# A change to a kernel

A Trainium2 kernel in raw Bass. Each change is traced through the code before it is run; then its result is given, and at the end why.

## The inputs

From the reference program:

~~~python
kernel_name = 'mk_recurrent_d1_jaxref_r4_507147'
_drawn_inputs = setup_inputs
def setup_inputs(seed: int=0):
    np.random.seed(seed)
    _w = jnp.asarray
    def _L0_attn_setup():
        import jax, jax.numpy as jnp
        import numpy as np
        import math
        NUM_RFS = 256
        DIM = 256
        OUT_DIM = 256
        B, S = (4, 512)
        def _rfs(xw, ab, AB, gs):
            dot_products = jnp.einsum('...d,rd->...r', xw, ab[:, None] * gs)
            correction = (0.5 * jnp.sum(xw * xw, axis=-1))[..., None] * (ab * ab)
            return 1.0 / math.sqrt(NUM_RFS) * AB * jnp.exp(dot_products - correction)
        key = jax.random.key(seed)
        k1, k2, k3, k4 = jax.random.split(key, 4)
        x = jax.random.normal(k1, (B, S, DIM), dtype=jnp.float32) * 0.03
        input_weights = jax.random.normal(k2, (OUT_DIM, DIM), dtype=jnp.float32) * 0.03
        xis = jax.random.uniform(k3, (NUM_RFS,), dtype=jnp.float32) * 0.5
        proj_matrix = jax.random.normal(k4, (NUM_RFS, DIM), dtype=jnp.float32)
        return {'x': x, 'input_weights': input_weights, 'xis': xis, 'proj_matrix': proj_matrix}
    _L0_attn_in = _L0_attn_setup()
    def _L0_ffn_setup():
        import jax, jax.numpy as jnp
        import numpy as np
        D_IN, D_HID = (256, 1024)
        def _ternary(key, shape):
            return jax.random.randint(key, shape, -1, 2).astype(jnp.float32)
        def _tlin(x, w, s):
            return jnp.einsum('bsi,oi->bso', x, w) * s
        key = jax.random.key(seed)
        ks = jax.random.split(key, 12)
        inv = lambda fan: 1.0 / np.sqrt(fan).astype(np.float32)
        return {'x': jax.random.normal(ks[0], (4, 512, D_IN), dtype=jnp.float32), 'w1_w': _ternary(ks[1], (D_HID, D_IN)), 'w1_s': jax.random.uniform(ks[2], (D_HID,), dtype=jnp.float32) * inv(D_IN), 'w2_w': _ternary(ks[3], (D_HID, D_IN)), 'w2_s': jax.random.uniform(ks[4], (D_HID,), dtype=jnp.float32) * inv(D_IN), 'h1_w': _ternary(ks[5], (D_HID, D_HID)), 'h1_s': jax.random.uniform(ks[6], (D_HID,), dtype=jnp.float32) * inv(D_HID), 'h2_w': _ternary(ks[7], (D_HID, D_HID)), 'h2_s': jax.random.uniform(ks[8], (D_HID,), dtype=jnp.float32) * inv(D_HID), 'w3_w': _ternary(ks[9], (D_IN, D_HID)), 'w3_s': jax.random.uniform(ks[10], (D_IN,), dtype=jnp.float32) * inv(D_HID)}
    _L0_ffn_in = _L0_ffn_setup()
    _d = {'L0_attn_x': _L0_attn_in['x'], 'L0_attn_input_weights': _L0_attn_in['input_weights'], 'L0_attn_xis': _L0_attn_in['xis'], 'L0_attn_proj_matrix': _L0_attn_in['proj_matrix'], 'L0_ffn_w1_w': _L0_ffn_in['w1_w'], 'L0_ffn_w1_s': _L0_ffn_in['w1_s'], 'L0_ffn_w2_w': _L0_ffn_in['w2_w'], 'L0_ffn_w2_s': _L0_ffn_in['w2_s'], 'L0_ffn_h1_w': _L0_ffn_in['h1_w'], 'L0_ffn_h1_s': _L0_ffn_in['h1_s'], 'L0_ffn_h2_w': _L0_ffn_in['h2_w'], 'L0_ffn_h2_s': _L0_ffn_in['h2_s'], 'L0_ffn_w3_w': _L0_ffn_in['w3_w'], 'L0_ffn_w3_s': _L0_ffn_in['w3_s']}
    _x0 = _d['L0_attn_x']
    _d['L0_attn_x'] = jax.random.normal(jax.random.fold_in(jax.random.key(seed), 1), (8, 1024, 256), dtype=_x0.dtype)
    del _x0
    return _d
def setup_inputs(seed=0):
    import zlib
    import numpy as np
    out = dict(_drawn_inputs(seed))
    spreads = {}
    factors = {}
    for name, (base, spread) in spreads.items():
        noise = np.random.default_rng([zlib.crc32(name.encode()), seed]).standard_normal(out[name].shape)
        drawn = base * np.exp(spread * noise) if base else spread * noise
        out[name] = jnp.asarray(drawn.astype(out[name].dtype))
    for name, factor in factors.items():
        out[name] = (out[name] * factor).astype(out[name].dtype)
    return out
~~~

## The kernel

This version passes the check below. Lines that stand in the diff are not repeated here, as marked.

~~~python
from contextlib import ExitStack
import concourse.bass as bass
from concourse import mybir
P = 128
D = 256
H = 1024
R = 256
T = 512
NB = T // P
KD = D // P
KH = H // P
RSQRT_SEED = float(0x5F3759DF)
ALU = mybir.AluOpType
ACT = mybir.ActivationFunctionType
F32 = mybir.dt.float32
F32R = mybir.dt.float32r
I32 = mybir.dt.int32
FF, DOT, H1, H2, USES = 0, 8, 10, 18, 26
NSTAGE = 3
PAIRS = [(2, 3), (6, 7), (0, 1)]
BANK_DOT = (6, 7)
BANK_XT = (6, 7)
BANK_Y = (0, 1)
# ... lines 24 to 29 stand in the diff
    out = [("w1", k) for k in range(KD)] + [("w2", k) for k in range(KD)]
    out += [("h1", k) for k in range(KH)] + [("h2", k) for k in range(KH)]
    out += [("w3", k) for k in range(0, KH, 4)]
    return out
def build(nc, x, win, proj, cols_in, w3s_in, wT, out):
    NT = x.shape[0] // T
    chunks = layer_chunks()
    n_of = {name: sum(c[0] == name for c in chunks) for name in ("w1", "w2", "h1", "h2", "w3")}
    cover = [n_of["w1"] + n_of["w2"], n_of["h1"], n_of["h2"] + n_of["w3"]]
    upto = [cover[0], cover[0] + cover[1], sum(cover)]
    with ExitStack() as ctx:
        def sb(name, shape, dt=F32):
            return ctx.enter_context(nc.sbuf_tensor(name, shape, dt))
        def sem(name):
            return ctx.enter_context(nc.semaphore(name))
        W = {
            "w1": sb("w1", [P, KD, H], F32R), "w2": sb("w2", [P, KD, H], F32R),
            "h1": sb("h1", [P, KH, H], F32R), "h2": sb("h2", [P, KH, H], F32R),
# ... lines 48 to 67 stand in the diff
        ones = sb("ones", [P, 1])
        ck = sb("ck", [P, 32])
        ckr = sb("ckr", [P, 3])
        flags = sb("flags", [1, 3], I32)
        st = sb("st", [P, NB, 6])
# ... lines 73 to 110 stand in the diff
        lay = ("ff", "h1", "h2", "w3")
        g_raw = {n: [sem(f"g_raw_{n}{i}") for i in range(2)] for n in lay}
        g_lo = {n: sem("g_lo_" + n) for n in lay}
        p_us = {n: sem("p_us_" + n) for n in lay}
# ... lines 115 to 128 stand in the diff
        block = ctx.enter_context(nc.Block())
        def chunk_dst(i):
            name, k = chunks[i]
            if name == "w3":
                return W[name][:, k:k + 4, :].rearrange("p a b -> p (a b)")
# ... lines 134 to 156 stand in the diff
            def store(t):
                for j in range(2):
                    sp.wait_ge(v_o, 2 * t + j + 1)
                    sp.dma_start(o_t[t][:, 2 * j:2 * j + 2, :], res[:, 2 * j:2 * j + 2, :]).then_inc(s_out, 16)
            for t in range(NT):
                if t:
                    store(t - 1)
                    sp.wait_ge(s_out, 32 * t)
                sp.dma_start(res[:, :, :], x_t[t]).then_inc(s_res, 16)
                if t + 2 < NT:
                    load_x(t + 2)
            store(NT - 1)
            sp.wait_ge(s_out, 32 * NT)
        @block.gpsimd
# ... lines 171 to 180 stand in the diff
                n0 = t * len(pieces)
                def fetch(c):
                    if n0 + c >= 2:
                        pool.wait_ge(g_lo[name], n0 + c - 1)
                    src = pieces[c][0]
                    slot = piece[:, c % 2, :].rearrange("p (a b) -> p a b", a=src.shape[1])
                    pool.dma_start(slot, src).then_inc(g_raw[name][c % 2], 16)
                fetch(0)
                for c, (_, rounded) in enumerate(pieces):
                    if c + 1 < len(pieces):
                        fetch(c + 1)
                    pool.wait_ge(g_raw[name][c % 2], 16 * ((n0 + c) // 2 + 1))
                    if n0 + c >= 2:
                        pool.wait_ge(p_us[name], n0 + c - 1)
                    a = rounded.shape[1]
                    slot = piece[:, c % 2, :].rearrange("p (a b) -> p a b", a=a)
                    dst = lo[:, c % 2, :].rearrange("p (a b) -> p a b", a=a)
                    pool.tensor_tensor(dst, slot, rounded.bitcast(F32), ALU.subtract).then_inc(g_lo[name], 1)
            def pieces_of(name, m):
                blk = slice(m * P, (m + 1) * P)
                return [(w_kpm[name][:, k:k + 2, blk], W[name][:, k:k + 2, blk])
                        for k in range(0, w_kpm[name].shape[1], 2)]
            pieces = {n: [q for m in range(KH) for q in pieces_of(n, m)] for n in ("h1", "h2")}
            pieces["ff"] = [q for m in range(KH) for n in ("w1", "w2") for q in pieces_of(n, m)]
            pieces["w3"] = [(w_kpm["w3"][:, k:k + 1, :], W["w3"][:, k:k + 1, :])
                            for b in range(NB) for k in range(KH)]
            def load_flag(n):
                pool.wait_ge(v_fl, n + 1)
                return pool.value_load(flags[0:1, n:n + 1])
            rounds = {}
            for t in range(NT + 1):
                if t == 0:
                    rounds[0] = load_flag(0)
                if t < NT:
                    with pool.If(rounds[0] > 0):
                        if t:
                            pool.wait_ge(p_st, USES * t)
                        stream("ff", t, pieces["ff"])
                if t:
                    with pool.If(rounds[2] > 0):
                        pool.wait_ge(p_st, USES * t + (DOT if t < NT else 0))
                        stream("w3", t - 1, pieces["w3"])
                if t == NT:
                    break
                if t == 0:
                    rounds[1] = load_flag(1)
                with pool.If(rounds[1] > 0):
                    pool.wait_ge(p_st, USES * t + H1)
                    stream("h1", t, pieces["h1"])
                if t == 0:
                    rounds[2] = load_flag(2)
                with pool.If(rounds[2] > 0):
                    pool.wait_ge(p_st, USES * t + H2)
                    stream("h2", t, pieces["h2"])
        @block.tensor
        def _(pe):
            def transposes(dst, src, blk):
# ... lines 238 to 272 stand in the diff
                for name, c, piece_terms in more:
                    pe.wait_ge(g_lo[name], c + 1)
                    for stat, mov in piece_terms:
                        mm = pe.matmul(dst, stat, mov, start=False, stop=False)
                    mm.then_inc(p_us[name], 1)
                return pe.matmul(dst, *terms[-1], start=False, stop=True)
            def gated(t, general):
                for m in range(KH):
                    i = USES * t + FF + m
                    if m == 0 and t:
                        pe.wait_ge(a_st, USES * (t - 1) + H2 + 6)
                    elif m == 2:
# ... lines 285 to 291 stand in the diff
                    for n, name in enumerate(("w1", "w2")):
                        c = 2 * m + n
                        terms = [(W[name][:, k, blk], xT[:, k, xh, :]) for k in range(KD) for xh in range(2)]
                        more = [("ff", 2 * KH * t + c, [(lo[:, c % 2, k * P:(k + 1) * P], xT[:, k, xh, :])
                                                         for k in range(KD) for xh in range(2)])] if general else []
                        last = group(ps[:, PAIRS[m % 3][n], :], terms, more)
                    last.then_inc(p_st, 1)
            def hidden(t, layer, general):
                name, base = (("h1", H1), ("h2", H2))[layer]
                act = buf(t, layer)
                for m in range(KH):
                    i = USES * t + base + m
                    if m >= 4 or layer == 1:
                        pe.wait_ge(a_st, i - 3)
                    elif m == 0:
                        pe.wait_ge(v_b, KH * t + 7)
                    elif m >= 2 and t:
                        pe.wait_ge(v_y, 2 * (t - 1) + m - 1)
                    blk = slice(m * P, (m + 1) * P)
                    terms = [(W[name][:, k, blk], act[:, k, h, :]) for k in range(KH) for h in range(2)]
                    more = []
                    if general:
                        for kc in range(KH // 2):
                            more.append((name, 4 * KH * t + 4 * m + kc,
                                         [(lo[:, kc % 2, q * P:(q + 1) * P], act[:, 2 * kc + q, h, :])
                                          for q in range(2) for h in range(2)]))
                    if m == 0:
                        before = USES * t + (FF if layer == 0 else H1)
                        pe.wait_ge(v_st, before + KH)
                    group(ps[:, hidden_bank(m), :], terms, more).then_inc(p_st, 1)
            def down(t, general):
                act = buf(t, 2)
                for b in range(NB):
                    if b == 0:
                        pe.wait_ge(v_st, USES * (t + 1))
                        if t + 1 < NT:
                            pe.wait_ge(v_b, KH * (t + 1) + 6)
                    tok = slice(b * P, (b + 1) * P)
                    terms = [(act[:, k, h, tok], W["w3"][:, k, :]) for k in range(KH) for h in range(2)]
                    more = [("w3", NB * KH * t + KH * b + k, [(act[:, k, h, tok], lo[:, k % 2, :]) for h in range(2)])
                            for k in range(KH)] if general else []
                    last = group(ps[:, BANK_Y[b // 2], (b % 2) * D:(b % 2 + 1) * D], terms, more)
                    if b % 2:
                        last.then_inc(p_y, 1)
            def mix(t):
                for b in range(NB):
                    if b == 0:
                        pe.wait_ge(v_st, USES * t + DOT + 2)
                        if t == 0:
                            pe.wait_ge(v_fl, 3)
                            pe.wait_ge(v_wt, 2)
# ... lines 343 to 349 stand in the diff
                    if b % 2:
                        last.then_inc(p_s, 1)
            def either(flag, layer):
                with pe.If(flag > 0):
# ... lines 354 to 379 stand in the diff
                if t:
# ... lines 381 to 386 stand in the diff
                if t == 0:
                    flag_sum(1)
                    rounds[1] = load_flag(1)
                either(rounds[1], lambda general: hidden(t, 0, general))
                if t == 0:
                    flag_sum(2)
                if t + 1 < NT:
                    turn_x(t + 1)
                mix(t)
# ... lines 396 to 422 stand in the diff
                        if t == 0:
                            take(TAKE[FF][m])
                        to_stage(USES * t + FF + m, PAIRS[m % 3][0], ACT.Silu, scale_col(0, m))
                if t:
                    for j in range(2):
                        act.wait_ge(v_y, 2 * (t - 1) + j + 1)
# ... lines 429 to 441 stand in the diff
            def link(ins):
                chained[0] += 1
                ins.then_inc(v_c, 1)
                dve.wait_ge(v_c, chained[0])
            at = iter(range(len(chunks)))
# ... lines 447 to 453 stand in the diff
                        n = upto.index(i + 1)
                        dve.wait_ge(v_ck, i + 1)
                        dve.reduce_sum(ckr[:, n:n + 1], ck[:, upto[n] - cover[n]:upto[n]],
                                       mybir.AxisListType.X).then_inc(v_ckr, 1)
                        waiting.append(n)
            waiting = []
# ... lines 460 to 477 stand in the diff
                link(dve.bn_stats(st[:, b, :], xin[:, b, :]))
                return dve.bn_aggr(mv[:, b, :], st[:, b, :])
            def rstd():
                var, y, u = sm[:, 0, :], sm[:, 1, :], sm[:, 2, :]
# ... lines 482 to 500 stand in the diff
                    if n == 3:
# ... lines 502 to 552 stand in the diff
                        i = USES * t + FF + m
                        if t == 0:
                            take(TAKE[FF][m])
                        full = stage[:, i % NSTAGE, :]
                        dve.wait_ge(a_st, i + 1)
                        dve.scalar_tensor_tensor(out=full, in0=ps[:, PAIRS[m % 3][1], :], scalar=scale_col(1, m),
                                                 in1=full, op0=ALU.mult, op1=ALU.mult).then_inc(v_b, 1)
                        dve.wait_ge(v_b, KH * t + m + 1)
# ... lines 561 to 581 stand in the diff
                    split(F[:, r, 0, :], F[:, r, 1, :], stage[:, i % NSTAGE, :]).then_inc(v_st, 1)
                if t == 0:
                    give_flag()
                for layer, base in ((0, H1), (1, H2)):
                    for m in range(KH):
# ... lines 587 to 592 stand in the diff
                        if layer == 0 and m < 7 and t + 1 < NT:
                            part(t + 1, m)
                    if layer == 0:
                        if t == 0:
                            give_flag()
                        if t + 1 < NT:
                            turned(t + 1)
def kernel(**inputs):
    import numpy as np
    import concourse.bacc as bacc
    from concourse.bass_utils import run_bass_kernel_spmd as run
    a = {k.removeprefix("L0_"): np.asarray(v) for k, v in inputs.items()}
    x = a["attn_x"]
    def by_partition(v):
        return v.reshape(-1, P).T
    arrays = {
        "in_x": x.reshape(-1, D),
        "in_win": a["attn_input_weights"],
        "in_proj": a["attn_proj_matrix"],
        "in_cols": np.concatenate([by_partition(a[n]) for n in
                                   ("ffn_w1_s", "ffn_w2_s", "ffn_h1_s", "ffn_h2_s", "attn_xis")], axis=1),
        "in_w3s": np.broadcast_to(a["ffn_w3_s"], (P, D)),
    }
    for n in ("w1", "w2", "h1", "h2", "w3"):
        arrays["in_" + n] = a[f"ffn_{n}_w"].T
    arrays = {k: np.ascontiguousarray(v) for k, v in arrays.items()}
    nc = bacc.Bacc("TRN2", target_bir_lowering=False, num_devices=1)
    t = {k: nc.dram_tensor(k, v.shape, mybir.dt.from_np(v.dtype), kind="ExternalInput").ap()
         for k, v in arrays.items()}
    out = nc.dram_tensor("out_0", arrays["in_x"].shape, F32, kind="ExternalOutput").ap()
    build(nc, t["in_x"], t["in_win"], t["in_proj"], t["in_cols"], t["in_w3s"],
          {n: t["in_" + n] for n in ("w1", "w2", "h1", "h2", "w3")}, out)
    r = run(nc, [arrays], core_ids=[0])
    return r.results[0]["out_0"].reshape(x.shape)
~~~

## The check

Each version is built for the chip and then run in the instruction-level simulator with its race detector on. The run must end, and the outputs must be finite and agree with the reference within bounds. A version can fail by a data race, a semaphore race, a deadlock, NaN or inf, wrong values, a read of memory that it has not written, or a refusal by the build. The simulator fills memory that was never written with NaN and refuses most reads of bytes that still belong to an earlier tile.

## Change 1, to the kernel above

~~~diff
--- before.py
+++ after.py
@@ -24,6 +24,10 @@
 BANK_S = (4, 5)
 BANK_Q = 5
 BANK_FLAG = 4
+BANK_PT = 1
+BANK_WT = 0
+BANK_QW = 4
+BANK_DW = 4
 def hidden_bank(m):
     return (m + 2) % 4
 def layer_chunks():
@@ -48,20 +52,21 @@
             "w3": sb("w3", [P, KH, D], F32R),
         }
         PT = sb("PT", [P, 2, KD, R], F32R)
-        C4 = sb("C4", [P, R], F32R)
         WS = sb("WS", [P, 2, KD, D], F32R)
-        A = [sb("bufA", [P, KH, 2, T], F32R), sb("bufB", [P, KH, 2, T], F32R)]
+        with nc.sbuf_tensor("land", [P, KH, 1024], F32) as land:
+            pass
+        bufB = sb("bufB", [P, KH, 2, T], F32R)
+        A = [sb("bufA", [P, KH, 2, T], F32R), bufB]
         xT = sb("xT", [P, KD, 2, T], F32R)
         F = sb("F", [P, KD, 2, T], F32R)
-        qrow = sb("qrow", [P, T], F32R)
+        qrow = sb("qrow", [P, T])
         stage = sb("stage", [P, NSTAGE, T])
         xin = sb("xin", [P, NB, D])
         res = sb("res", [P, NB, D])
         yt = sb("yt", [P, 2, T])
-        raw = sb("raw", [P, 1024])
         piece = sb("piece", [P, 2, 256])
         lo = sb("lo", [P, 2, 256], F32R)
-        Q4 = sb("Q4", [P, 4 * (NB - 1) + P])
+        QB = sb("QB", [P, NB, P])
         cols = sb("cols", [P, 34])
         w3s = sb("w3s", [P, D])
         ident = sb("ident", [P, P])
@@ -73,38 +78,49 @@
         mv = sb("mv", [P, NB, 2])
         sm = sb("sm", [P, 4, NB])
         ss = sb("ss", [P, NB])
-        small = sb("small", [P, 8])
+        ssw = sb("ssw", [P, KD])
+        ab2 = sb("ab2", [P, KD])
+        amp = sb("amp", [P, 3, KD])
         ps = ctx.enter_context(nc.psum_tensor("ps", [P, 8, T], F32))
         s_par = sem("s_par")
         s_pj = sem("s_pj")
+        s_w3s = sem("s_w3s")
         s_wi = sem("s_wi")
         s_x = sem("s_x")
         s_res = sem("s_res")
         s_out = sem("s_out")
         g_cst = sem("g_cst")
-        p_tp = sem("p_tp")
+        p_pw = sem("p_pw")
+        p_qw = sem("p_qw")
         p_fl = sem("p_fl")
         p_dw = sem("p_dw")
         p_xT = sem("p_xT")
+        p_q = sem("p_q")
         p_st = sem("p_st")
         p_y = sem("p_y")
         p_s = sem("p_s")
         a_ck = sem("a_ck")
         a_ab = sem("a_ab")
+        a_pj = sem("a_pj")
+        a_sqw = sem("a_sqw")
+        a_sq = sem("a_sq")
         a_ew = sem("a_ew")
         a_st = sem("a_st")
         a_y = sem("a_y")
         v_c = sem("v_c")
         v_ck = sem("v_ck")
-        v_pj = sem("v_pj")
-        v_q4 = sem("v_q4")
+        v_qw = sem("v_qw")
         v_pt = sem("v_pt")
+        v_dw = sem("v_dw")
         v_wt = sem("v_wt")
         v_ckr = sem("v_ckr")
         v_fl = sem("v_fl")
         v_xn = sem("v_xn")
+        v_qb = sem("v_qb")
+        v_qr = sem("v_qr")
         v_xT = sem("v_xT")
         v_b = sem("v_b")
+        v_e = sem("v_e")
         v_st = sem("v_st")
         v_y = sem("v_y")
         v_o = sem("v_o")
@@ -115,14 +131,23 @@
         def scale_col(layer, m):
             return cols[:, 8 * layer + m:8 * layer + m + 1]
         xis = cols[:, 32:34]
-        q4 = Q4[:, 0:4 * NB].rearrange("p (b c) -> p b c", c=4)
         def buf(t, layer):
             return A[(3 * t + layer) % 2]
-        slots = [raw[:, :], res[:, :, :].rearrange("p a b -> p (a b)"), yt[:, :, :].rearrange("p a b -> p (a b)")]
-        NS = len(slots)
+        NS = KH + 2
+        flat = [v[:, :, :].rearrange("p a b -> p (a b)") for v in (res, yt)]
+        slots = [land[:, k, :] for k in range(KH)] + flat
         s_ck = [sem(f"s_ck{i}") for i in range(NS)]
-        pj = slots[1].rearrange("p (a b) -> p a b", a=4)[:, 0:2, :]
-        wi = slots[2].rearrange("p (a b) -> p a b", a=4)[:, 0:2, :]
+        slot_of = [0, 1, 2, 3, 4, 5, 6, 7, 0, 1, 2, 3, 4, 5, 6, 7, 8, 9, 4, 5, 6, 7]
+        assert len(slot_of) == len(chunks)
+        def landed(i):
+            return s_ck[slot_of[i]], 16 * slot_of[:i + 1].count(slot_of[i])
+        def in_slot_before(i):
+            return max((j for j in range(i) if slot_of[j] == slot_of[i]), default=None)
+        pj = slots[8].rearrange("p (a b) -> p a b", a=4)[:, 0:2, :]
+        wi = slots[9].rearrange("p (a b) -> p a b", a=4)[:, 0:2, :]
+        QBw = slots[9][:, 2 * D:3 * D].rearrange("p (a b) -> p a b", a=2)
+        qw = slots[9][:, 3 * D:4 * D]
+        WF = wi
         w_kpm = {n: w.rearrange("(k p) m -> p k m", p=P) for n, w in wT.items()}
         x_t = x.rearrange("(t p b) d -> t p b d", p=P, b=NB)
         o_t = out.rearrange("(t p b) d -> t p b d", p=P, b=NB)
@@ -134,23 +159,26 @@
             return W[name][:, k, :]
         @block.sync
         def _(sp):
+            sp.dma_start(xin[:, :, :], x_t[0]).then_inc(s_x, 16)
             sp.dma_start(cols[:, :], cols_in).then_inc(s_par, 16)
             sp.dma_start(pj[:, :, :], proj.rearrange("(a p) d -> p a d", p=P)).then_inc(s_pj, 16)
             sp.dma_start(wi[:, :, :], win.rearrange("(a p) d -> p a d", p=P)).then_inc(s_wi, 16)
-            sp.dma_start(xin[:, :, :], x_t[0]).then_inc(s_x, 16)
-            sp.dma_start(w3s[:, :], w3s_in).then_inc(s_par, 16)
             def load_x(t):
                 sp.wait_ge(p_xT, t)
+                sp.wait_ge(a_sq, NB * t)
                 sp.dma_start(xin[:, :, :], x_t[t]).then_inc(s_x, 16)
             for i, (name, k) in enumerate(chunks):
-                if i == 1:
-                    sp.wait_ge(p_tp, 2)
-                    sp.wait_ge(v_q4, 1)
-                if i >= NS:
-                    sp.wait_ge(v_ck, i - NS + 1)
+                if slot_of[i] == 8:
+                    sp.wait_ge(p_pw, 2)
+                    sp.wait_ge(a_sqw, 2)
+                    sp.wait_ge(v_wt, 2)
+                if in_slot_before(i) is not None:
+                    sp.wait_ge(v_ck, in_slot_before(i) + 1)
                 n = 4 if name == "w3" else 1
-                sp.dma_start(slots[i % NS].rearrange("p (a b) -> p a b", a=n),
-                             w_kpm[name][:, k:k + n, :]).then_inc(s_ck[i % NS], 16)
+                sp.dma_start(slots[slot_of[i]].rearrange("p (a b) -> p a b", a=n),
+                             w_kpm[name][:, k:k + n, :]).then_inc(landed(i)[0], 16)
+                if i + 1 == upto[0]:
+                    sp.dma_start(w3s[:, :], w3s_in).then_inc(s_w3s, 16)
                 if i + 1 == upto[1] and NT > 1:
                     load_x(1)
             sp.wait_ge(v_ck, len(chunks))
@@ -171,10 +199,7 @@
         def _(pool):
             pool.memset(ident[:, :], 0.0).then_inc(g_cst, 1)
             pool.memset(ones[:, :], 1.0).then_inc(g_cst, 1)
-            pool.memset(Q4[:, :], 0.0).then_inc(g_cst, 1)
-            pool.memset(C4[:, :].bitcast(F32), 0.0).then_inc(g_cst, 1)
-            pool.memset(qrow[:, :].bitcast(F32), 0.0).then_inc(g_cst, 1)
-            pool.wait_ge(g_cst, 5)
+            pool.wait_ge(g_cst, 2)
             pool.affine_select(out=ident[:, :], in_=ident[:, :], compare_op=ALU.not_equal, fill=1.0,
                                base=0, pattern=[[-1, P]], channel_multiplier=1).then_inc(g_cst, 1)
             def stream(name, t, pieces):
@@ -238,35 +263,29 @@
                 for b in range(src.shape[1]):
                     last = pe.transpose(dst[:, b * P:(b + 1) * P], src[:, b, blk * P:(blk + 1) * P], ident[:, :])
                 return last
-            def norm_rows():
-                for b in range(NB):
-                    last = pe.transpose(ps[:, BANK_Q, b * P:(b + 1) * P], Q4[:, 4 * b:4 * b + P], ident[:, :])
-                return last
             def load_flag(n):
                 pe.wait_ge(v_fl, n + 1)
                 return pe.value_load(flags[0:1, n:n + 1])
             def flag_sum(n):
                 pe.wait_ge(v_ckr, n + 1)
-                pe.matmul(ps[0:1, BANK_FLAG, n:n + 1], ckr[:, n:n + 1], ones[:, :],
+                if n:
+                    pe.wait_ge(v_dw, 2)
+                pe.matmul(ps[0:1, BANK_FLAG, D + n:D + n + 1], ckr[:, n:n + 1], ones[:, :],
                           start=True, stop=True).then_inc(p_fl, 1)
             def dot(dst, r, src, n):
-                first = True
-                for kd in range(KD):
-                    for wh in range(2):
-                        for xh in range(2):
-                            pe.matmul(dst, PT[:, wh, kd, r * P:(r + 1) * P], src[:, kd, xh, 0:n],
-                                      start=first, stop=False)
-                            first = False
-                return pe.matmul(dst, C4[:, r * P:(r + 1) * P], qrow[:, 0:n], start=False, stop=True)
+                return group(dst, [(PT[:, wh, kd, r * P:(r + 1) * P], src[:, kd, xh, 0:n])
+                                   for kd in range(KD) for wh in range(2) for xh in range(2)])
             def turn_x(t):
                 pe.wait_ge(v_xn, t + 1)
                 if t:
-                    pe.wait_ge(v_o, 2 * (t - 1))
                     pe.wait_ge(a_st, USES * (t - 1) + DOT + 2)
-                norm_rows()
                 for kd in range(KD):
                     last = transposes(ps[:, BANK_XT[kd], :], xin, kd)
                 last.then_inc(p_xT, 1)
+                pe.wait_ge(v_qb, t + 1)
+                if t:
+                    pe.wait_ge(v_o, 2 * (t - 1))
+                transposes(ps[:, BANK_Q, :], QB, 0).then_inc(p_q, 1)
             def group(dst, terms, more=()):
                 for n, (stat, mov) in enumerate(terms[:-1]):
                     pe.matmul(dst, stat, mov, start=(n == 0), stop=False)
@@ -285,7 +304,7 @@
                         if t:
                             pe.wait_ge(a_st, USES * t)
                         else:
-                            pe.wait_ge(a_ew, 2)
+                            pe.wait_ge(v_pt, 2)
                     elif m >= 3:
                         pe.wait_ge(v_b, KH * t + m - 2)
                     blk = slice(m * P, (m + 1) * P)
@@ -343,7 +362,7 @@
                         else:
                             pe.wait_ge(v_o, 2 * t)
                     if b == 2 and t + 1 < NT:
-                        pe.wait_ge(v_xT, 3 * (t + 1) + 1)
+                        pe.wait_ge(v_qr, t + 2)
                     tok = slice(b * P, (b + 1) * P)
                     terms = [(F[:, r, h, tok], WS[:, g, r, :]) for r in range(KD) for h in range(2) for g in range(2)]
                     last = group(ps[:, BANK_S[b // 2], (b % 2) * D:(b % 2 + 1) * D], terms)
@@ -354,26 +373,24 @@
                     layer(True)
                 with pe.Else():
                     layer(False)
-            pe.wait_ge(g_cst, 6)
-            pe.wait_ge(v_pj, 2)
+            pe.wait_ge(g_cst, 3)
+            pe.wait_ge(a_pj, 2)
             for kd in range(KD):
-                last = transposes(ps[:, 6, kd * R:(kd + 1) * R], pj, kd)
-            last.then_inc(p_tp, 1)
+                last = transposes(ps[:, BANK_PT, kd * R:(kd + 1) * R], pj, kd)
+            last.then_inc(p_pw, 1)
             pe.wait_ge(s_wi, 16)
             for kd in range(KD):
-                last = transposes(ps[:, 7, kd * D:(kd + 1) * D], wi, kd)
-            last.then_inc(p_tp, 1)
-            pe.wait_ge(v_q4, 1)
-            norm_rows().then_inc(p_tp, 1)
-            pe.wait_ge(v_pt, 3)
-            for r in range(KD):
-                dot(ps[:, r, 0:D], r, F, D).then_inc(p_dw, 1)
+                last = transposes(ps[:, BANK_WT, kd * D:(kd + 1) * D], wi, kd)
+            last.then_inc(p_pw, 1)
+            pe.wait_ge(v_qw, 1)
+            transposes(ps[:, BANK_QW, 0:D], QBw, 0).then_inc(p_qw, 1)
             turn_x(0)
             rounds = {}
             for t in range(NT + 1):
                 if t < NT:
-                    pe.wait_ge(v_xT, 3 * (t + 1))
+                    pe.wait_ge(v_xT, 2 * (t + 1))
                     if t == 0:
+                        pe.wait_ge(v_qr, 1)
                         flag_sum(0)
                         rounds[0] = load_flag(0)
                     either(rounds[0], lambda general: gated(t, general))
@@ -381,6 +398,9 @@
                     either(rounds[2], lambda general: down(t - 1, general))
                 if t == NT:
                     break
+                if t == 0:
+                    for r in range(KD):
+                        dot(ps[:, BANK_DW, r * D:(r + 1) * D], r, F, D).then_inc(p_dw, 1)
                 pe.wait_ge(v_b, KH * (t + 1))
                 for r in range(KD):
                     dot(ps[:, BANK_DOT[r], :], r, xT, T).then_inc(p_st, 1)
@@ -396,27 +416,41 @@
                 if t == 0:
                     rounds[2] = load_flag(2)
                 either(rounds[2], lambda general: hidden(t, 1, general))
-        TAKE = {"start": [cover[0]], FF: [1] * KH, H1: [1, 1, 2, 1, 1, 2, 1, 1]}
+        TAKE = {"start": [cover[0]], FF: [1] * KH, H1: [2, 2, 2, 1, 1, 1, 1, 0]}
         assert sum(TAKE[FF]) == cover[1] and sum(TAKE[H1]) == cover[2]
         @block.scalar
         def _(act):
             at = iter(range(len(chunks)))
             def take(n):
                 for i in [next(at) for _ in range(n)]:
-                    act.wait_ge(s_ck[i % NS], 16 * (i // NS + 1))
-                    act.activation(chunk_dst(i), slots[i % NS], ACT.Identity).then_inc(a_ck, 1)
+                    act.wait_ge(*landed(i))
+                    act.activation(chunk_dst(i), slots[slot_of[i]], ACT.Identity).then_inc(a_ck, 1)
             def to_stage(i, bank, func, scale=1.0):
                 act.wait_ge(p_st, i + 1)
                 if i >= NSTAGE:
                     act.wait_ge(v_st, i - NSTAGE + 1)
                 act.activation(stage[:, i % NSTAGE, :], ps[:, bank, :], func, scale=scale).then_inc(a_st, 1)
-            act.wait_ge(s_par, 32)
-            act.activation(small[:, 2:4], xis, ACT.Exp).then_inc(a_ab, 1)
-            for r in range(KD):
-                act.wait_ge(p_dw, r + 1)
-                act.activation(stage[:, 1 + r, 0:D], ps[:, r, 0:D], ACT.Exp).then_inc(a_ew, 1)
+            def squares(dst, src, scratch, signal, before):
+                if before:
+                    act.wait_ge(signal, before)
+                act.activation(ps[:, BANK_Q, scratch:scratch + D], src, ACT.Square, accum_out=dst).then_inc(signal, 1)
+            def norms(t):
+                act.wait_ge(v_xn, t + 1)
+                if t:
+                    act.wait_ge(v_qb, t)
+                    act.wait_ge(v_o, 2 * (t - 1))
+                for b in range(NB):
+                    squares(ss[:, b:b + 1], xin[:, b, :], 0, a_sq, NB * t + b)
+            act.wait_ge(s_par, 16)
+            act.activation(amp[:, 0, :], xis, ACT.Exp).then_inc(a_ab, 1)
+            act.wait_ge(s_pj, 16)
+            for a in range(KD):
+                act.activation(pj[:, a, :], pj[:, a, :], ACT.Copy, scale=xis[:, a:a + 1]).then_inc(a_pj, 1)
+            act.wait_ge(s_wi, 16)
+            for a in range(KD):
+                squares(ssw[:, a:a + 1], wi[:, a, :], D, a_sqw, a)
+            norms(0)
             take(TAKE["start"][0])
-            act.wait_ge(v_wt, 2)
             for t in range(NT + 1):
                 if t < NT:
                     for m in range(KH):
@@ -429,13 +463,22 @@
                         act.activation(yt[:, j, :], yt[:, j, :], ACT.Silu).then_inc(a_y, 1)
                 if t == NT:
                     break
+                if t == 0:
+                    for r in range(KD):
+                        act.wait_ge(v_dw, r + 1)
+                        act.activation(WF[:, r, :], WF[:, r, :], ACT.Exp).then_inc(a_ew, 1)
                 for r in range(KD):
-                    to_stage(USES * t + DOT + r, BANK_DOT[r], ACT.Exp)
+                    i = USES * t + DOT + r
+                    act.wait_ge(v_e, KD * t + r + 1)
+                    full = stage[:, i % NSTAGE, :]
+                    act.activation(full, full, ACT.Exp).then_inc(a_st, 1)
                 for layer, base in ((0, H1), (1, H2)):
                     for m in range(KH):
                         if t == 0 and layer == 0:
                             take(TAKE[H1][m])
                         to_stage(USES * t + base + m, hidden_bank(m), ACT.Gelu, scale_col(2 + layer, m))
+                        if layer == 0 and m == 5 and t + 1 < NT:
+                            norms(t + 1)
         @block.vector
         def _(dve):
             chained = [0]
@@ -447,7 +490,8 @@
             def take(n):
                 for i in [next(at) for _ in range(n)]:
                     dve.wait_ge(a_ck, i + 1)
-                    dve.scalar_tensor_tensor(out=slots[i % NS], in0=slots[i % NS], scalar=1.0,
+                    slot = slots[slot_of[i]]
+                    dve.scalar_tensor_tensor(out=slot, in0=slot, scalar=1.0,
                                              in1=chunk_dst(i).bitcast(F32), op0=ALU.mult, op1=ALU.not_equal,
                                              accum_out=ck[:, i:i + 1]).then_inc(v_ck, 1)
                     if i + 1 in upto:
@@ -460,18 +504,17 @@
             def give_flag():
                 n = waiting.pop()
                 dve.wait_ge(p_fl, n + 1)
-                dve.tensor_copy(flags[0:1, n:n + 1], ps[0:1, BANK_FLAG, n:n + 1]).then_inc(v_fl, 1)
+                dve.tensor_copy(flags[0:1, n:n + 1], ps[0:1, BANK_FLAG, D + n:D + n + 1]).then_inc(v_fl, 1)
             def split(hi, rest, full):
                 link(dve.tensor_copy(hi, full))
                 return dve.tensor_tensor(rest, full, hi.bitcast(F32), ALU.subtract)
             def norm_cols(dst, sums):
-                link(dve.tensor_scalar(dst[:, :, 0].bitcast(F32R), sums, 0.5, None, ALU.mult))
-                dve.tensor_copy(dst[:, :, 1], dst[:, :, 0])
-                link(dve.scalar_tensor_tensor(out=dst[:, :, 2], in0=sums, scalar=0.5, in1=dst[:, :, 0],
-                                              op0=ALU.mult, op1=ALU.subtract))
-                return dve.tensor_copy(dst[:, :, 3], dst[:, :, 2])
-            def squares(dst, src):
-                link(dve.tensor_tensor_reduce(ps[:, BANK_Q, 0:D], src, src, 1.0, 0.0, ALU.mult, ALU.add, dst))
+                for b in range(dst.shape[1]):
+                    last = dve.tensor_scalar(dst[:, b, :], sums[:, b:b + 1].to_broadcast([P, P]), -0.5, None, ALU.mult)
+                return last
+            def exponent(out, prods, r, norm):
+                return dve.scalar_tensor_tensor(out=out, in0=norm, scalar=ab2[:, r:r + 1], in1=prods,
+                                                op0=ALU.mult, op1=ALU.add)
             def stats(t, b):
                 if b == 0:
                     dve.wait_ge(s_x, 16 * (t + 1))
@@ -482,19 +525,13 @@
                 link(dve.tensor_scalar(var, mv[:, :, 1], 1e-5, None, ALU.add))
                 link(dve.tensor_scalar(y.bitcast(I32), var.bitcast(I32), 1, None, ALU.logical_shift_right))
                 link(dve.tensor_scalar(y.bitcast(I32), y.bitcast(I32), -1.0, RSQRT_SEED, ALU.mult, ALU.add))
-                for _ in range(4):
+                for _ in range(3):
                     link(dve.scalar_tensor_tensor(out=u, in0=y, scalar=-0.5, in1=y, op0=ALU.mult, op1=ALU.mult))
                     link(dve.tensor_tensor(u, u, var, ALU.mult))
                     link(dve.scalar_tensor_tensor(out=y, in0=u, scalar=1.5, in1=y, op0=ALU.add, op1=ALU.mult))
             def normalise(t, b):
                 return dve.tensor_scalar(xin[:, b, :], xin[:, b, :], mv[:, b, 0:1], sm[:, 1, b:b + 1],
                                          ALU.subtract, ALU.mult)
-            def norms(t):
-                for b in range(NB):
-                    squares(ss[:, b:b + 1], xin[:, b, :])
-                if t:
-                    dve.wait_ge(p_xT, t)
-                norm_cols(q4, ss[:, :]).then_inc(v_xn, 1)
             def part(t, n):
                 if n < 4:
                     last = stats(t, n)
@@ -502,51 +539,49 @@
                         link(last)
                 elif n == 4:
                     rstd()
-                elif n == 5:
                     for b in range(NB):
                         last = normalise(t, b)
-                    link(last)
+                    last.then_inc(v_xn, 1)
                 elif n == 6:
-                    norms(t)
+                    dve.wait_ge(a_sq, NB * (t + 1))
+                    if t:
+                        dve.wait_ge(p_q, t)
+                    norm_cols(QB, ss).then_inc(v_qb, 1)
             def turned(t):
                 dve.wait_ge(p_xT, t + 1)
-                dve.tensor_copy(qrow[0:4, :], ps[0:4, BANK_Q, :]).then_inc(v_xT, 1)
                 for kd in range(KD):
                     split(xT[:, kd, 0, :], xT[:, kd, 1, :], ps[:, BANK_XT[kd], :]).then_inc(v_xT, 1)
-            dve.wait_ge(s_par, 32)
-            dve.wait_ge(s_pj, 16)
-            for a in range(KD):
-                dve.tensor_scalar(pj[:, a, :], pj[:, a, :], xis[:, a:a + 1], None, ALU.mult).then_inc(v_pj, 1)
-            dve.wait_ge(g_cst, 5)
-            nab2 = small[:, 0:2]
-            link(dve.scalar_tensor_tensor(out=nab2, in0=xis, scalar=-1.0, in1=xis, op0=ALU.mult, op1=ALU.mult))
-            link(dve.tensor_copy(q4[:, 0:2, 0].bitcast(F32R), nab2))
-            link(dve.tensor_tensor(q4[:, 0:2, 1], nab2, q4[:, 0:2, 0], ALU.subtract))
-            dve.tensor_copy(q4[:, 0:2, 2:4], q4[:, 0:2, 0:2])
-            dve.wait_ge(s_wi, 16)
-            for a in range(KD):
-                squares(ss[:, a:a + 1], wi[:, a, :])
-            norm_cols(q4[:, 2:4, :], ss[:, 0:2]).then_inc(v_q4, 1)
-            dve.wait_ge(p_tp, 1)
-            split(PT[:, 0, :, :], PT[:, 1, :, :], ps[:, 6, :].rearrange("p (a b) -> p a b", a=KD)).then_inc(v_pt, 1)
-            dve.wait_ge(p_tp, 2)
-            split(F[:, :, 0, 0:D], F[:, :, 1, 0:D], ps[:, 7, :].rearrange("p (a b) -> p a b", a=KD)).then_inc(v_pt, 1)
-            dve.wait_ge(p_tp, 3)
-            dve.tensor_copy(C4[0:4, :], ps[0:4, BANK_Q, 0:R])
-            dve.tensor_copy(qrow[0:4, 0:D], ps[0:4, BANK_Q, R:R + D]).then_inc(v_pt, 1)
-            for n in range(7):
+                    if kd == 0 and t:
+                        norm_row(t)
+            def norm_row(t):
+                dve.wait_ge(p_q, t + 1)
+                dve.tensor_copy(qrow[:, :], ps[:, BANK_Q, :]).then_inc(v_qr, 1)
+            def final(t):
+                dve.wait_ge(s_res, 16 * (t + 1))
+                for j in range(2):
+                    dve.wait_ge(a_y, 2 * t + j + 1)
+                    dve.wait_ge(p_s, 2 * t + j + 1)
+                    link(dve.tensor_tensor(yt[:, j, :], yt[:, j, :], ps[:, BANK_S[j], :], ALU.mult))
+                    o = res[:, 2 * j:2 * j + 2, :].rearrange("p a b -> p (a b)")
+                    dve.tensor_tensor(o, o, yt[:, j, :], ALU.add).then_inc(v_o, 1)
+            for n in range(5):
                 part(0, n)
-            dve.wait_ge(a_ab, 1)
-            link(dve.tensor_scalar(small[:, 4:6], small[:, 2:4], 1.0 / 16.0, None, ALU.mult))
-            link(dve.tensor_tensor(small[:, 6:8], small[:, 4:6], small[:, 4:6], ALU.mult))
-            for r in range(KD):
-                dve.wait_ge(a_ew, r + 1)
-                w = stage[:, 1 + r, 0:D]
-                link(dve.tensor_scalar(w, w, small[:, 6 + r:7 + r], None, ALU.mult))
-                split(WS[:, 0, r, :], WS[:, 1, r, :], w).then_inc(v_wt, 1)
+            dve.wait_ge(a_sqw, 2)
+            norm_cols(QBw, ssw).then_inc(v_qw, 1)
+            part(0, 6)
             turned(0)
+            norm_row(0)
             take(TAKE["start"][0])
+            dve.wait_ge(p_pw, 2)
+            split(F[:, :, 0, 0:D], F[:, :, 1, 0:D],
+                  ps[:, BANK_WT, :].rearrange("p (a b) -> p a b", a=KD)).then_inc(v_pt, 1)
+            split(PT[:, 0, :, :], PT[:, 1, :, :],
+                  ps[:, BANK_PT, :].rearrange("p (a b) -> p a b", a=KD)).then_inc(v_pt, 1)
             give_flag()
+            dve.wait_ge(p_qw, 1)
+            dve.wait_ge(s_par, 16)
+            dve.tensor_tensor(ab2[:, :], xis, xis, ALU.mult)
+            link(dve.tensor_copy(qw, ps[:, BANK_QW, 0:D]))
             for t in range(NT + 1):
                 if t < NT:
                     for m in range(KH):
@@ -561,21 +596,36 @@
                         h = buf(t, 0)
                         split(h[:, m, 0, :], h[:, m, 1, :], full).then_inc(v_st, 1)
                 if t:
+                    dve.wait_ge(s_w3s, 16)
                     for j in range(2):
                         dve.wait_ge(p_y, 2 * (t - 1) + j + 1)
                         for b in range(2):
                             half = slice(b * D, (b + 1) * D)
                             last = dve.tensor_tensor(yt[:, j, half], ps[:, BANK_Y[j], half], w3s[:, :], ALU.mult)
                         last.then_inc(v_y, 1)
-                    dve.wait_ge(s_res, 16 * t)
-                    for j in range(2):
-                        dve.wait_ge(a_y, 2 * (t - 1) + j + 1)
-                        dve.wait_ge(p_s, 2 * (t - 1) + j + 1)
-                        link(dve.tensor_tensor(yt[:, j, :], yt[:, j, :], ps[:, BANK_S[j], :], ALU.mult))
-                        o = res[:, 2 * j:2 * j + 2, :].rearrange("p a b -> p (a b)")
-                        dve.tensor_tensor(o, o, yt[:, j, :], ALU.add).then_inc(v_o, 1)
                 if t == NT:
+                    final(t - 1)
                     break
+                if t == 0:
+                    dve.wait_ge(p_dw, 2)
+                    for r in range(KD):
+                        exponent(WF[:, r, :], ps[:, BANK_DW, r * D:(r + 1) * D], r, qw).then_inc(v_dw, 1)
+                    dve.wait_ge(a_ab, 1)
+                    link(dve.tensor_scalar(amp[:, 1, :], amp[:, 0, :], 1.0 / 16.0, None, ALU.mult))
+                    link(dve.tensor_tensor(amp[:, 2, :], amp[:, 1, :], amp[:, 1, :], ALU.mult))
+                for r in range(KD):
+                    i = USES * t + DOT + r
+                    dve.wait_ge(p_st, i + 1)
+                    dve.wait_ge(v_st, i - NSTAGE + 1)
+                    exponent(stage[:, i % NSTAGE, :], ps[:, BANK_DOT[r], :], r, qrow[:, :]).then_inc(v_e, 1)
+                if t:
+                    final(t - 1)
+                if t == 0:
+                    for r in range(KD):
+                        dve.wait_ge(a_ew, r + 1)
+                        w = WF[:, r, :]
+                        link(dve.tensor_scalar(w, w, amp[:, 2, r:r + 1], None, ALU.mult))
+                        split(WS[:, 0, r, :], WS[:, 1, r, :], w).then_inc(v_wt, 1)
                 for r in range(KD):
                     i = USES * t + DOT + r
                     dve.wait_ge(a_st, i + 1)
@@ -587,6 +637,7 @@
                         i = USES * t + base + m
                         if t == 0 and layer == 0:
                             take(TAKE[H1][m])
+                            dve.wait_ge(v_ck, cover[0] + cover[1] + sum(TAKE[H1][:m + 1]))
                         dve.wait_ge(a_st, i + 1)
                         h = buf(t, 1 + layer)
                         split(h[:, m, 0, :], h[:, m, 1, :], stage[:, i % NSTAGE, :]).then_inc(v_st, 1)
~~~

### Trace

1. Hunks in order.
 - Constants: `BANK_PT = 1`, `BANK_WT = 0`, `BANK_QW = BANK_DW = 4`.
 - Allocation: `C4`, `raw`, `Q4`, `small` go. `land` [P,8,1024] is allocated and released, then `bufB`, and `bufA` after it. `qrow` becomes plain fp32; `QB`, `ssw`, `ab2`, `amp` are new.
 - Semaphores: `s_w3s`, `p_pw`, `p_qw`, `p_q`, `a_pj`, `a_sqw`, `a_sq`, `v_qw`, `v_dw`, `v_qb`, `v_qr`, `v_e` come; `p_tp`, `v_pj`, `v_q4` go.
 - Slots: 10 landing slots (8 over `land`, then `res`, `yt`), `slot_of`, and `QBw`, `qw`, `WF` inside slot 9.
 - SP: `x` loads first, new chunk waits, `w3s` moved.
 - Pool: three memsets removed.
 - PE: norm rows become transposes of `QB`; flags move to columns D+n of bank 4; `dot` loses its correction matmul; weight features are computed after `gated(0)`.
 - ACT: squares, `pj` scaling, `norms`, in-place Exp on `stage`, `WF` Exp.
 - DVE: `exponent`, `norm_cols` by broadcast, `final`, three Newton rounds.

2. Overlay of `land`. Size is 8*1024*4 = 32 KiB per partition; `bufB` is KH*2*T*4 = 8*2*512*4 = 32 KiB. Released space followed by an equal allocation gives the same bytes, so `land` is an alias of `bufB` by design. `A` keeps bufA at index 0. `buf(0,0)` = A[0] = bufA and `buf(0,1)` = A[1] = bufB. So `bufB` is first written at t=0 in the h1 layer, m=0. Does any chunk still live in `land` then?

3. Chunks: w1 2, w2 2, h1 8, h2 8, w3 2, total 22, equal to `slot_of`'s length. cover = [4, 8, 10], upto = [4, 12, 22]. Slots by chunk: 0-7 in 0-7, 8-15 in 0-7, 16 in 8, 17 in 9, 18-21 in 4-7. `TAKE[H1]` = [2,2,2,1,1,1,1,0], sum 10, equal to cover[2].
 Chunks by m: m=0 takes 12,13 (slots 4,5); m=1 takes 14,15 (6,7); m=2 takes 16,17 (8,9); m=3 to m=6 take 18 to 21 (slots 4 to 7). Slot k overlays `bufB[:, k]`, since each is 4 KiB.
 DVE writes h[:, m] after take(m): m=0 to 3 write slots 0-3, last held by chunks 8-11, already checked in FF. m=4 writes slot 4, last held by chunk 18, taken at m=3. m=5: chunk 19, m=4. m=6: chunk 20, m=5. m=7: chunk 21, m=6. All are consumed before overwriting.

4. The consuming order across engines: ACT reads slot i first (`act.wait_ge(*landed(i))`), DVE waits a_ck i+1 then writes the slot and increments v_ck. The split after it is preceded by `dve.wait_ge(v_ck, cover[0] + cover[1] + sum(TAKE[H1][:m + 1]))`, values 14, 16, 18, 19, ... 22, which also orders the in-place DVE write with the later DVE write. Closed by that line.

5. Does SP reach chunk 16 in time? At i=16, `slot_of == 8`, waits are `p_pw` 2, `a_sqw` 2, `v_wt` 2. SP is in order, so chunks 17-21 wait as well. v_wt 2 comes from DVE in t=0 before the DOT split and before the h1 loop. It needs a_ew 1,2, which need v_dw 1,2, which need p_dw 2, which PE issues after `gated(0)`. gated(0) needs FF takes: chunks 4-11 only. Chunks 12-15 precede 16 with slot predecessors 4-7, v_ck 5-8, FF takes. No cycle so far. Between, i+1 == 12 triggers `load_x(1)`: p_xT 1 and a_sq 4. turn_x(0) gives p_xT, norms(0) gives a_sq 4; both are before. But xin must also be free: `normalise`'s reader transposes are done at p_xT, squares at a_sq. Closes.

6. Deadlock on prologue. ACT: s_par 16 (cols first), a_ab, pj scaling, squares of wi, norms(0) needs v_xn 1, then take start. DVE: parts 0-4 need s_x; v_xn; a_sqw 2; QBw; part 6 waits a_sq 4, QB, v_qb. Then `turned(0)` waits p_xT 1. PE: g_cst 3, a_pj 2, transposes pj, s_wi, transposes wi, v_qw, p_qw, turn_x(0): v_xn, p_xT, v_qb, p_q. No cycle. Pool's count is 2 memsets plus affine_select = 3, matching PE's `g_cst` 3.

 `flag_sum(0)` then needs v_ckr 1 from take start, which needs a_ck, chunks 0-3 loaded; PE first waits v_xT 2 and v_qr 1. give_flag follows p_fl 1 with two splits in between that need only p_pw. Closes.

7. PSUM banks in the prologue. PE writes pj transposes to bank 1, wi to bank 0, QBw to bank 4 columns 0-255, x to 6 and 7, QB to bank 5. ACT squares write bank 5 as scratch: wi at columns D.., x at 0... Does ACT's bank 5 write collide with PE's transposes into bank 5? PE waits v_qb 1, and DVE waited a_sq 4 before it; a_sqw 2 was also waited by DVE. Ordered. `squares` writes to the same scratch wait on the previous count (`before`), and a=0 of x against a_sqw uses other columns. Bank 4: QBw transposes, then flag_sum(0) at columns 256.., both PE, after. DVE reads flag 0 after p_fl 1 and qw after p_qw 1. PE next touches bank 4 in gated? PAIRS use 2,3,6,7,0,1, so no. PE's dot to bank 4 comes after gated(0), whose last groups wait v_b values that follow the qw copy on DVE; the qw copy is `link`ed, so it completes before. Yet the DW `start=True` at r=1 in the same bank follows a finished group r=0: data stay. r=0 covers columns 0-255, r=1 256-511, over flag 0, which has been read.

8. Flags 1 and 2 in bank 4 at columns 257, 258: `if n: pe.wait_ge(v_dw, 2)` orders them after DVE's `exponent` reads of bank 4. When do ACT or DVE use bank 4 then? mix writes BANK_S (4,5) after `pe.wait_ge(v_fl, 3)`. Closed. For flag 1, PE also waits v_ckr 2, raised in FF take at chunk 11. Flag 2 needs v_ckr 3 at chunk 21, m=6 of h1 on DVE; PE's flag_sum(2) is after hidden(0,0). DVE's third give_flag follows the h1 loop; fine.
 First give_flag after the loop `DOT`: `if t == 0: give_flag()` needs p_fl 2, from PE after the dots; PE's hidden lines before it (omitted) keep a passing shape.

9. DVE's WF wait: `dve.wait_ge(p_dw, 2)`, and WF = `wi` = slot 9 columns 0-511, QBw columns 512-767, qw 768-1023. wi was read by PE (p_pw 2) and ACT (a_sqw 2); DVE waited both. qw is linked. `ab2` is written just before the link, without its own link. Its first reader is `exponent(WF..)` after all of gated(0), with many instructions and `link`s between. Is the race detector content? ab2's `tensor_tensor` carries no increment; the following linked `tensor_copy(qw...)` increments v_c on completion, and ScalarE/VectorE queues are strict FIFO by the Trainium skill's PSUM page, so a later op's completed wait covers the earlier. The same pattern appears in `part(0,5)`'s several `normalise` calls with only the last signalling. Closes as the kernel's pattern of one signal on the last of several DVE ops (`last.then_inc`).

10. DVE reads of `qw` and `WF` in `exponent`: in0=norm in SBUF, in1 PSUM, scalar pointer SBUF: one PSUM operand, legal. `norm` is [P,256], prods [P,256]. Mathematically: norm_cols gives -0.5*sum broadcast over 128 columns, transposed so each row holds -0.5|x|² over tokens; times ab² plus dot. Correct. Transposing token b gives columns b*P onward; x's transposes use the same order.

11. `pj` in-place scaling by ACT and the split order: PT reads bank 1, F reads bank 0, v_pt 2. gated m=2 (PAIRS (0,1)) waits v_pt 2; m=0 and 1 use 2,3,6,7. m=1 writes banks 6,7 that hold x transposes; PE waited v_xT 2 before gated, with 2 increments per tile in `turned`. For t=1, `2*(t+1)` = 4. Good.
 F is then read by PE's dot after gated(0), with v_pt met. F is later overwritten by DVE split after a_st, which follows p_dw 2 via program order.

12. DOT stage: DVE `exponent` writes stage[i%3] with waits p_st i+1 and v_st i-2; ACT waits v_e 2t+r+1, Exp in place, a_st. For t=0, r=0: i=8, v_st 6; r=1: i=9, v_st 7. Both met after FF m=7 (v_st 8). ACT's stage read of the earlier use: DVE is the last reader via split. At t=1, i=34 after v_st 32. Good. BANK_DOT (6,7) are released for PE: turn_x(t+1) waits a_st USES*t+DOT+2, which follows v_e. Good.

13. qrow at t+1: `turned(1)` splits xT, then kd==0 calls `norm_row(1)`: waits p_q 2. PE's turn_x(1) raises p_xT 2, waits v_qb 2 and v_o 0, then transposes into bank 5. DVE part(1,6) ran at m=6 of h1, waiting a_sq 8. ACT norms(1) runs after m=5 to_stage: waits v_xn 2 (DVE part(1,4) at m=4), v_qb 1, v_o 0. DVE at m=6 waits a_st first, ACT does norms after m=5 and then m=6. No cycle. For t=2: `v_o` 2(t-1) = 2, raised by final(0) before DVE's h1 of tile 1. Met.
 ACT's bank 5 scratch: qrow's previous read and mix's bank 5 reads by `final` precede; `v_o` 2(t-1) covers. For t=1, mix(0) has not run yet, and norm_row(0)'s bank 5 read is only on v_qr; ACT waits v_qb 1, raised before norm_row(0). Is ACT ordered? v_xn 2 is later in DVE's order than norm_row(0), so yes.

14. PE mix(t): at b==2 bank 5 waits `v_qr, t+2`, the count of norm_row(t+1). mix(0) waits 2. Good. mix(0) also reads F with v_st 10 and WS v_wt 2.

15. `final(t-1)` is moved after `exponent` of tile t: it needs a_y and p_s 2t. PE mix(t-1) is issued before hidden(t-1,1), fine. ACT's a_y for t-1 comes after its FF loop, needing v_y, which DVE raises before. ACT then waits v_e, raised before final. No cycle. At t=1, PE's dot for banks 6,7 needs v_b 16 only; turn_x(2) waits v_o 2, raised by final(0).
 `down` writes banks 0,1, freed by v_b. hidden(1) m=2 waits v_y. Fine.

16. `res` and `yt` as slots: chunk 16 (w3 k=0) lands in `res`, chunk 17 in `yt`. SP's later `res` load is after `v_ck, 22`; yt's first write as yt is at t=1. pj reads by PE are closed by p_pw 2; the DVE's reads of WF precede v_wt 2: each r's increment is on its own split, after its reads of w, and v_wt 2 is on the final split. Slot 9's semaphore is first used for chunk 17, value 16. s_x increments of load_x are apart.

17. `w3s` waits s_w3s 16 in DVE. s_par has one increment of 16 now. ACT's scale_col and DVE both waited s_par 16; Pool does not read cols. SP's s_par, one DMA. Closed.

18. Operands: `accum_out` with Square into PSUM fp32 is legal. `to_broadcast([P, P])` input has step 0. QB [P,4,128], 2 KiB; `transposes(…, QB, 0)` loops 4 blocks; QBw loops 2. `norm_cols(QB, ss)` passes tensor handles; `dst.shape[1]`, `dst[:, b, :]` and `sums[:, b:b+1]` index as handles do. fp32 transposes pair fp32 ident. QB rewrite waits p_q t. All initialised: QBw fully written.
 `group` is defined after `dot`, but called later: a closure.

19. Three Newton rounds: the seed error about 3.4e-2 falls to 1.8e-3, 5e-6, then about 4e-11, below fp32. Values hold. Plain fp32 `qrow` removes rounding. Space: `bufB` replaces nothing new; raw (4 KiB), C4 and Q4 go, QB 2 KiB comes, so less is used.

20. ACT in-place `pj` scaling with a `[P,1]` scale from cols is legal, and its Exp of xis into `amp` is followed by a_ab, which DVE waits on. `amp[:,1]` and `[:,2]` are linked.

21. Weighing: the riskiest access is the h1 output landing in `bufB` over chunk slots; it closes by the `v_ck` wait and by slot k being emptied before m=k. Next is bank 5's sharing, closed by v_qr, v_qb and v_o. No fault stands, so the forecast is a pass, with residue in the aliasing of `land` and the omitted lines.

Verdict before the run: it passes the check (chance of passing: 80 in 100).

### Result

The version passed the check.

## Why change 1 passed

A near version failed with a semaphore race:

~~~text
SemaphoreRace: Activation (I-31986) waits for semaphore $100 s_par >= 16, which can be met by SP (I-53) (incremented it to 16) and also by SP (I-60) (incremented it to 32): on hardware the wait may pass after either.
~~~

From that version to this one (the hunks that bear on the fault; 10 others are left out):

~~~diff
--- before.py
+++ after.py
@@ -85,4 +85,5 @@
         s_par = sem("s_par")
         s_pj = sem("s_pj")
+        s_w3s = sem("s_w3s")
         s_wi = sem("s_wi")
         s_x = sem("s_x")
@@ -178,5 +179,5 @@
                              w_kpm[name][:, k:k + n, :]).then_inc(landed(i)[0], 16)
                 if i + 1 == upto[0]:
-                    sp.dma_start(w3s[:, :], w3s_in).then_inc(s_par, 16)
+                    sp.dma_start(w3s[:, :], w3s_in).then_inc(s_w3s, 16)
                 if i + 1 == upto[1] and NT > 1:
                     load_x(1)
@@ -594,4 +597,5 @@
                         split(h[:, m, 0, :], h[:, m, 1, :], full).then_inc(v_st, 1)
                 if t:
+                    dve.wait_ge(s_w3s, 16)
                     for j in range(2):
                         dve.wait_ge(p_y, 2 * (t - 1) + j + 1)
~~~

The rule behind the message, where DMAs raise one semaphore: a DMA's increment that a wait does not count must be ordered after the wait or after the DMA increments that it counts. The Trainium skill's DMA page gives a ground for it: when two DMAs in flight share one semaphore, a wait can pass before the earlier one has fully landed.

The weak spot is the lowered threshold. The old kernel sent both `cols` and `w3s` on `s_par`, and ACT and DVE waited `s_par` 32, so only both transfers could meet it. Change 1 lets ACT begin at `act.wait_ge(s_par, 16)`, before `w3s` is needed. That is sound if `cols` is the sole user of `s_par`.

It is. The `w3s` load ends in `.then_inc(s_w3s, 16)`, and DVE runs `dve.wait_ge(s_w3s, 16)` before `w3s[:, :]` is read at t = 1.

The near version still sent `w3s` with `.then_inc(s_par, 16)`. The message has SP I-53 raising `s_par` to 16 and I-60 raising it to 32, likely the `cols` and `w3s` loads. Nothing makes SP hold the second until ACT's wait has passed or the first has landed. The three hunks that add `s_w3s`, move the increment and add the DVE wait remove that. The `bufB` overlay is separate and is kept by the `v_ck` wait before `split`.

On a chip. No chip run of this version is shown, and a pass in the simulator leaves that open.

The trace in hindsight. The forecast was right. Step 17 decided it, "s_par has one increment of 16 now", though briefly, and step 21 ranked the `land` overlay and bank 5 as the riskiest instead. Step 16 is false in "chunk 16 (w3 k=0)": chunks 12 to 19 are h2, so chunk 16 is h2 with k = 4, and w3 is chunks 20 and 21. Step 9 is false in "`part(0,5)`'s several `normalise` calls": the change removes the n == 5 branch, and they run in part 4. Step 10 is false in "DVE reads of `qw` and `WF`": `exponent` writes `WF` and reads `qw`. Steps 8 and 21 are false in calling lines omitted: every marked gap stands in the diff, the PE lines before `flag_sum(1)` included. The pass settles the doubts about the overlay, bank 5 and `ab2` for the simulator only.

To carry over. When a change lowers the threshold of a wait on a semaphore that several DMAs raise, list every DMA still raising it and check that each later one starts only after the wait has passed or after the DMAs it counts have landed.
